# A change to a kernel

A Trainium2 kernel in raw Bass. Each change is traced through the code before it is run; then its result is given, and at the end why.

## The inputs

From the reference program:

~~~python
kernel_name = 'mk_flamingo_gated_d1_seqx_r4_ed6da2'
~~~

The reference program's inputs, by name, type and shape:

~~~text
x: float32 [8, 512, 512]
ctx_2048: float32 [8, 1601, 512]
g_xattn: float32 [1]
g_ffn: float32 [1]
L0_xattn_wq: float32 [512, 512]
L0_xattn_bq: float32 [512]
L0_xattn_wkv: float32 [1024, 512]
L0_xattn_bkv: float32 [1024]
L0_xattn_wp: float32 [512, 512]
L0_xattn_bp: float32 [512]
L0_ffn_gate_w: float32 [32, 512]
L0_ffn_gate_bias: float32 [32]
L0_ffn_w1: float32 [32, 512, 256]
L0_ffn_w2: float32 [32, 256, 512]
L0_ffn_w3: float32 [32, 512, 256]
L0_ffn_shared_gate: float32 [512, 512]
L0_ffn_shared_up: float32 [512, 512]
L0_ffn_shared_down: float32 [512, 512]
~~~

## The kernel

This version passes the check below. Parts that the changes do not touch are left out, as marked.

~~~python
from contextlib import ExitStack
import concourse.bass as bass
from concourse import mybir
FP32, FP16, BF16, I32, U32 = (mybir.dt.float32, mybir.dt.float16, mybir.dt.bfloat16,
                              mybir.dt.int32, mybir.dt.uint32)
ALU = mybir.AluOpType
ACT = mybir.ActivationFunctionType
X_AXIS = mybir.AxisListType.X
B, N, D = 8, 512, 512
M = 1601
HEADS, DH = 16, 32
P = 128
TT = N // P
DC = D // P
KT = (M + P - 1) // P
GROUPS, GH = 4, 4
PIECES = 4
PIECE = [M // PIECES + (1 if i < M % PIECES else 0) for i in range(PIECES)]
PIECE_AT = [sum(PIECE[:i]) for i in range(PIECES)]
PAIRS = PIECES // 2
MAX_WIDE = [max(PIECE[2 * i:2 * i + 2]) for i in range(PAIRS)]
MAX_AT = [(PIECE_AT[2 * i], PIECE_AT[2 * i + 1] + PIECE[2 * i + 1] - MAX_WIDE[i]) for i in range(PAIRS)]
E, TOPK, EGROUPS, EPG, CAP, F, FS = 32, 4, 4, 8, 128, 256, 512
TOK = B * N
FSC, FC = FS // P, F // P
KSPLIT = 3 * DH
# ... lines 27 to 29 left out
CT_SLOTS = 3
SBANKS, NBANKS, HALVES = 2, 4, 3
# ... lines 32 to 38 left out
O_SCALE, O_ROUND, O_CLIP, O_INT, O_TURN, Y_AT = 3, (4, 5), (5, 6), (7, 8), 9, 10
H_STATS, H_STD, H_RSTD, H_NORM, LATE_HEADS = 0, 1, 2, (3, 4), 10
HALF_TILES = (range(TT // 2), range(TT // 2, TT))
# ... lines 42 to 47 stand in the diff
    return min(P, M - t * P)
def group(b, g):
    return b * GROUPS + g
def step_of(b, g, kt):
    return group(b, g) * KT + kt
def adds_before(s):
    return (s // KT) * len(POOL_STEPS) + POOL_STEPS.index(s % KT)
def key_tiles(b, g):
    return [("k", b, g, i) for i in range(PIECES)]
# ... lines 57 to 62 left out
def lead_tiles(b, g, kt):
    nb, ng = (b, g + 1) if g + 1 < GROUPS else (b + 1, 0)
# ... lines 65 to 67 left out
def fill_tiles(b, g, kt):
    nb, ng = (b, g + 1) if g + 1 < GROUPS else (b + 1, 0)
# ... lines 70 to 78 left out
    if g == 0 and b:
        tiles += [("v", b, t) for t in V_AT if V_AT[t] == kt]
        tiles += head_tiles(b - 1, GROUPS - 1) if kt == 2 else []
# ... lines 82 to 89 left out
    if g == GROUPS - 1 and b + 1 < B:
# ... lines 91 to 94 left out
def first_tiles():
    order = []
    for t in range(KT):
        order.append(("ctxT", 0, t))
        if values_after(t) is not None:
            order.append(("v", 0, values_after(t)))
    left = [("v", 0, t) for t in range(KT) if ("v", 0, t) not in order]
    return order + key_tiles(0, 0) + x_tiles(0) + [("q", 0, 0)] + left + max_tiles(0, 0) + [("maxT", 0, 0)]
# ... lines 103 to 115 stand in the diff
    def __init__(self):
        order = [("setup", name, c) for name in ("wqT", "wpT", "wkT", "wvT") for c in range(DC)]
        order += [("setup", "gateT"), ("setup", "swp")]
        order += first_tiles()
        for at in steps():
            order += lead_tiles(*at) + fill_tiles(*at)
        order += head_tiles(B - 1, GROUPS - 1) + [("hT", 0, c) for c in range(DC)] + [("logits", 0)]
        for f in range(B):
            order += ffn_tiles(f)
        order += [("hgT", 0)]
        for e in range(E):
            order += [("eg", e), ("eu", e)] + ([("hgT", e + 1)] if e + 1 < E else []) + [("ey", e)]
        assert len(set(order)) == len(order)
        self.banks, self.count, self.before = {}, {}, {}
        uses, held, at = [0] * NBANKS, [None] * NBANKS, 0
        for key in order:
# ... lines 132 to 142 left out
    def last_bank(self, *key):
        return self.banks[key][-1]
    def done(self, *key):
        return self.count[key]
class Steps:
    def __init__(self, engine, sem, wait_carrier=None):
        self.engine, self.sem, self.wait_carrier = engine, sem, wait_carrier
# ... lines 150 to 159 left out
def build(nc, x, ctx_in, g_xattn, g_ffn, wq, bq, wkv, bkv, wp, bp, gate_w, gate_bias, w1, w2, w3,
# ... lines 161 to 163 left out
    h_scr = nc.dram_tensor("h_rows", [TOK + CAP, D], FP32).ap()
    h_v = h_scr[0:TOK, :].rearrange("(b t p) d -> b p t d", p=P, t=TT)
    x1_scr = nc.dram_tensor("x1_rows", [TOK, D], FP32).ap()
    x1_v = x1_scr.rearrange("(b t p) d -> b p t d", p=P, t=TT)
    slot_scr = nc.dram_tensor("slot_rows", [CAP * E, 2], FP32).ap()
    slot_v = slot_scr.rearrange("(c e) w -> c e w", e=E)
# ... lines 170 to 172 left out
    ring = Ring()
    ctx = ExitStack()
    with ctx:
        def sb(name, shape, dt):
            return ctx.enter_context(nc.sbuf_tensor(name, shape, dt))
        def sem(name):
            return ctx.enter_context(nc.semaphore(name))
# ... lines 180 to 187 left out
        wqT = sb("wqT", [P, DC, D], BF16)
        wpT = sb("wpT", [P, DC, D], BF16)
        wkv_hi = sb("wkv_hi", [P, 2, DC, D], FP16)
        wkv_lo = sb("wkv_lo", [P, 2, DC, D], FP16)
# ... lines 192 to 195 left out
        swp_row = sb("swp_row", [P, D], FP32)
        bp_row = sb("bp_row", [P, D], FP32)
        bv_row = sb("bv_row", [P, D], FP32)
# ... lines 199 to 201 left out
        xin = sb("xin", [P, TT, D], FP32)
        work = sb("work", [P, TT, D], FP32)
        q_int = sb("q_int", [P, TT, D], BF16)
        qT_int = sb("qT_int", [P, DC, N], BF16)
        oT_int = sb("oT_int", [P, DC, N], BF16)
# ... lines 207 to 215 left out
        sx_row = sb("sx_row", [P, N], FP32)
        ctx_raw = sb("ctx_raw", [P, CT_SLOTS, D], FP32)
        ctx_hi_flat = sb("ctx_hi", [P, DC * M], FP16)
        ctx_hi = ctx_hi_flat[:, :].rearrange("p (c m) -> p c m", c=DC)
        ctx_lo_flat = sb("ctx_lo", [P, DC * M], FP16)
        ctx_lo = ctx_lo_flat[:, :].rearrange("p (c m) -> p c m", c=DC)
        v_sb = sb("v_sb", [P, KT, D], FP32)
        qf = sb("qf", [P, N], FP32)
        zero_rows = qf
        q_hi = sb("q_hi", [P, N], FP16)
        q_lo = sb("q_lo", [P, N], FP16)
        k_hi = sb("k_hi", [P, M], FP16)
# ... lines 228 to 234 stand in the diff
        probs = sb("probs", [P, HALVES, GH, N], FP32)
        oT_sb = sb("oT_sb", [P, N], FP32)
        sum_sb = sb("sum_sb", [P, N], FP32)
        gate_raw = sum_sb[0:E, :]
        prob_acc = sb("prob_acc", [P, GH, N], FP32)
        rsum = sb("rsum", [P, TT, GH], FP32)
# ... lines 241 to 247 stand in the diff
        picked = v_sb[:, 9, :].rearrange("p (t k e) -> p t k e", t=TT, k=TOPK)
        scores, biased, masked, cum = (v_sb[:, 10, i * TT * E:(i + 1) * TT * E].rearrange("p (t e) -> p t e", t=TT)
                                       for i in range(4))
        top8 = v_sb[:, 11, 0:TT * E].rearrange("p (t q e) -> p t q e", t=TT, q=EGROUPS)
# ... lines 252 to 259 left out
        eidxf = sb("eidxf", [P, TT, TOPK], FP32)
        chosen = sb("chosen", [P, TT, E], BF16)
        carry = sb("carry", [P, E], FP32)
        pos = sb("pos", [P, TT, TOPK], FP32)
        over = sb("over", [P, TT, TOPK], FP32)
        slotf = sb("slotf", [P, TT, TOPK], FP32)
        slot = sb("slot", [P, TT, TOPK], I32)
        wk = sb("wk", [P, TT, TOPK], FP32)
        wsum = sb("wsum", [P, TT], FP32)
        wrec = sb("wrec", [P, TT], FP32)
        payload = sb("payload", [P, TT, TOPK, 2], FP32)
        slot_init = sb("slot_init", [P, E, 2], FP32)
        payload_i = payload[:, :, :, :].bitcast(I32)
        token = sb("token", [P, TT, TOPK], FP32)
# ... lines 274 to 284 stand in the diff
        e_y = [p_sb[:, 4 + u, :] for u in range(2)]
        e_act = p_sb[:, 6, :].rearrange("p (u f n) -> p u f n", u=2, f=FC)
        e_sig, e_gsil = p_sb[:, 7, 0:FC * P], p_sb[:, 7, FC * P:2 * FC * P]
        e_slots = slot_init
# ... lines 289 to 296 left out
        shared_in = sem("shared_in")
# ... lines 298 to 300 left out
        bank_full = [sem(f"bank_full{i}") for i in range(NBANKS)]
# ... lines 302 to 336 left out
        probs_ready = sem("probs_ready")
# ... lines 338 to 340 left out
        heads_copied = sem("heads_copied")
        sums_copied = sem("sums_copied")
        h_ready = sem("h_ready")
        h_out = sem("h_out")
        x1_out = sem("x1_out")
        h_back = sem("h_back")
        x1_back = sem("x1_back")
        scores_read = sem("scores_read")
        sig_ready = sem("sig_ready")
        chosen_ready = sem("chosen_ready")
        act_ready = sem("act_ready")
        out_ready = sem("out_ready")
        out_written = sem("out_written")
# ... lines 354 to 360 stand in the diff
        e_act_ready = sem("e_act_ready")
        e_y_ready = sem("e_y_ready")
        rows_added = [sem(f"rows_added{h}") for h in range(2)]
        block = ctx.enter_context(nc.Block())
        def full(eng, *key):
            eng.wait_ge(bank_full[ring.last_bank(*key)], ring.done(*key))
            return r_ps[ring.bank(*key)]
        def free_of(*key):
            return bank_free[ring.last_bank(*key)]
        def wait_read(eng, *key):
            eng.wait_ge(free_of(*key), ring.done(*key))
        @block.sync
        def _(sp):
            w_v = {"wq": wq.rearrange("(r p) d -> p r d", p=P), "wp": wp.rearrange("(r p) d -> p r d", p=P),
                   "wk": wkv[0:D, :].rearrange("(r p) d -> p r d", p=P),
                   "wv": wkv[D:2 * D, :].rearrange("(r p) d -> p r d", p=P)}
            sp.dma_start(probs[:, 0], w_v["wq"]).then_inc(raw_w_in[0], DMA)
            sp.dma_start(probs[:, 1], w_v["wp"]).then_inc(raw_w_in[1], DMA)
            for dst, src in ((bq_col, bq), (bk_col, bkv[0:D])):
                sp.dma_start(dst[:, :], src.rearrange("(r p) -> p r", p=P), allow_slow_non_contiguous=True).then_inc(small_in, DMA)
            for dst, src in ((bp_row, bp), (bv_row, bkv[D:2 * D]), (gbias, gate_bias)):
                sp.dma_start(dst[:, :], src.rearrange("(o n) -> o n", o=1).to_broadcast([P, src.shape[0]])
                             ).then_inc(small_in, DMA)
            for i, g_ in enumerate((g_xattn, g_ffn)):
# ... lines 385 to 388 left out
            sp.dma_start(probs[:, 0], w_v["wk"]).then_inc(raw_w_in[0], DMA)
            sp.wait_ge(w_int_ready, 2)
            sp.dma_start(probs[:, 1], w_v["wv"]).then_inc(raw_w_in[1], DMA)
# ... lines 392 to 394 left out
            sp.dma_start(slot_v, slot_init[:, :, :]).then_inc(rows_init, DMA)
            def context_in(b, t):
                last = (b, t - CT_SLOTS) if t >= CT_SLOTS else (b - 1, t - CT_SLOTS + KT - (KT % CT_SLOTS))
                if t >= CT_SLOTS:
                    key = ("ctxT", b, t - CT_SLOTS)
                    sp.wait_ge(bank_full[ring.last_bank(*key)], ring.done(*key))
                elif b:
                    key = ("ctxT", b - 1, max(u for u in range(KT) if u % CT_SLOTS == t))
                    sp.wait_ge(bank_full[ring.last_bank(*key)], ring.done(*key))
                sp.dma_start(ctx_raw[0:rows(t), t % CT_SLOTS, :], ctx_in[b, t * P:t * P + rows(t), :]
                             ).then_inc(ctx_raw_in[t % CT_SLOTS], DMA)
            def stack_queries(b, g, heads):
                sp.wait_ge(q_split, group(b, g) + 1)
                for j in heads:
                    src = slice(j * DH, (j + 1) * DH)
                    for k, part in enumerate((q_hi, q_hi, q_lo)):
                        sp.dma_start(q_stack[k * DH:(k + 1) * DH, g % 2, j, :], part[src, :]).then_inc(stack_in[j], DMA)
            def stack_keys(b, g, heads):
                wait_read(sp, "k", b, g, PIECES - 1)
                for j in heads:
                    src = slice(j * DH, (j + 1) * DH)
                    for k, part in enumerate((k_hi, k_lo, k_hi)):
                        sp.dma_start(k_stack[k * DH:(k + 1) * DH, g % 2, j, :], part[src, :]).then_inc(stack_in[j], DMA)
# ... lines 418 to 426 left out
            def maxima_turned(b, g):
                sp.wait_ge(max_row_ready, group(b, g) + 1)
                sp.dma_start(q_stack[KSPLIT:KSPLIT + 1, g % 2, :, :].rearrange("o j n -> o (j n)"),
                             max_row[:, :]).then_inc(max_in, DMA)
            def rows_out(b):
                sp.wait_ge(h_ready, (b + 1) * TT)
                sp.dma_start(h_v[b], work[:, :, :]).then_inc(h_out, DMA)
                sp.dma_start(x1_v[b], xin[:, :, :]).then_inc(x1_out, DMA)
            for t in range(KT):
                if t == 1:
                    sp.dma_start(xin[:, :, :], x_v[0]).then_inc(x_in, DMA)
# ... lines 438 to 440 left out
            for b in range(B):
                for g in range(GROUPS):
                    if g == 0 and b:
                        sp.wait_ge(x_quantised, (b + 1) * TT)
                        sp.dma_start(xin[:, :, :], x_v[b - 1]).then_inc(x_again, DMA)
                    nb, ng = (b, g + 1) if g + 1 < GROUPS else (b + 1, 0)
# ... lines 447 to 450 left out
                    if g == 1 and b + 1 < B:
                        sp.wait_ge(x_quantised, (b + 1) * TT)
                        if b:
                            sp.wait_ge(x1_out, b * DMA)
                        sp.dma_start(xin[:, :, :], x_v[b + 1]).then_inc(x_in, DMA)
                        for t in range(CT_SLOTS):
                            context_in(b + 1, t)
                    if g == 2 and b + 1 < B:
                        for t in range(CT_SLOTS, KT):
# ... lines 460 to 502 stand in the diff
        def _(pe):
            def open_tile(*key):
                for k, count in ring.before[key]:
                    pe.wait_ge(bank_free[k], count)
                return r_ps[ring.bank(*key)]
            def close(last, *key):
                last.then_inc(bank_full[ring.last_bank(*key)], 1)
            pe.wait_ge(consts_ready, 1)
            for w, name in enumerate(("wqT", "wpT")):
# ... lines 512 to 517 left out
            for w, name in enumerate(("wkT", "wvT")):
                pe.wait_ge(raw_w_in[w], 2 * DMA)
                for c in range(DC):
                    ps = open_tile("setup", name, c)
                    for r in range(4):
                        last = nc.tensor.transpose(ps[:, r * P:(r + 1) * P], probs[:, w, r, c * P:(c + 1) * P], ident[:, :])
# ... lines 524 to 539 left out
            def tile(key):
# ... lines 541 to 590 left out
                elif kind == "max":
# ... lines 592 to 596 left out
                    for ps, at in zip(r_ps[ring.bank(*key):], MAX_AT[i]):
                        last = nc.tensor.matmul(ps[:, 0:w], q_stack[0:KSPLIT, g % 2, j, qt * P:(qt + 1) * P],
                                                k_stack[0:KSPLIT, g % 2, j, at:at + w], start=True, stop=True)
# ... lines 600 to 618 left out
                elif kind == "y":
# ... lines 620 to 622 left out
                    ps = open_tile(*key)
                    for c in range(DC):
                        last = nc.tensor.matmul(ps[:, :], oT_int[:, c, t * P:(t + 1) * P], wpT[:, c, :],
                                                start=(c == 0), stop=(c == DC - 1))
                elif kind == "hT":
                    c = key[2]
                    pe.wait_ge(h_back, (b + 1) * DMA)
                    ps = open_tile(*key)
                    for t in range(TT):
                        last = nc.tensor.transpose(ps[:, t * P:(t + 1) * P], h_in[b % 2][:, t, c * P:(c + 1) * P], ident[:, :])
                elif kind == "logits":
                    for c in range(DC):
                        wait_read(pe, "hT", b, c)
                    ps = open_tile(*key)
                    for t in range(TT):
                        for c in range(DC):
                            last = nc.tensor.matmul(ps[:, t * E:(t + 1) * E], hT[:, c, t * P:(t + 1) * P], gateT[:, c, :],
                                                    start=(c == 0), stop=(c == DC - 1))
                elif kind in ("gate", "up"):
                    wt, f = (sg if kind == "gate" else su), key[2]
                    ps = open_tile(*key)
                    for c in range(DC):
                        last = nc.tensor.matmul(ps[:, :], wt[:, c, f * P:(f + 1) * P], hT[:, c, :],
                                                start=(c == 0), stop=(c == DC - 1))
                elif kind == "cum":
# ... lines 648 to 653 left out
                elif kind == "total":
# ... lines 655 to 657 left out
                elif kind == "down":
                    t = key[2]
                    pe.wait_ge(act_ready, b * FSC + FSC)
                    ps = open_tile(*key)
                    for f in range(FSC):
                        last = nc.tensor.matmul(ps[:, :], actT[:, f, t * P:(t + 1) * P], sd[:, f, :],
                                                start=(f == 0), stop=(f == FSC - 1))
                close(last, *key)
            def scores_of(s, g, j):
# ... lines 667 to 670 left out
                if s * GH + j >= SBANKS:
                    pe.wait_ge(probs_ready, s * GH + j - SBANKS + 1)
                nc.tensor.matmul(s_ps[j % SBANKS][0:w, :], k_stack[:, g % 2, j, kt * P:kt * P + w],
                                 q_stack[:, g % 2, j, :], start=True, stop=True).then_inc(scores_ready, 1)
            def heads_of(s):
# ... lines 676 to 681 left out
                pe.wait_ge(probs_ready, s * GH + GH)
# ... lines 683 to 723 left out
            last_step = step_of(B - 1, GROUPS - 1, KT - 1)
            heads_of(last_step)
            sums_of(last_step)
            accumulated_sums(B * GROUPS - 1)
            for key in head_tiles(B - 1, GROUPS - 1) + [("hT", 0, c) for c in range(DC)] + [("logits", 0)]:
                tile(key)
            pe.wait_ge(shared_in, 3 * DMA)
# ... lines 731 to 733 left out
            def rows_transposed(e):
                pe.wait_ge(e_rows_in[e % UN], (e // UN + 1) * DMA)
                ps = open_tile("hgT", e)
                for c in range(DC):
                    last = nc.tensor.transpose(ps[:, c * P:(c + 1) * P], e_rows[e % UN][:, c * P:(c + 1) * P], ident[:, :])
# ... lines 739 to 760 stand in the diff
        def _(act):
            act.wait_ge(small_in, 8 * DMA)
            act.wait_ge(rounder_ready, 1)
            nc.scalar.activation(tanhs[:, :], tanhs[:, :], ACT.Tanh).then_inc(tanh_ready, 1)
            for w, name in enumerate(("wqT", "wpT")):
                dst = (wqT, wpT)[w]
                for c in range(DC):
                    ps = full(act, "setup", name, c)[:, :].bitcast(BF16)
                    nc.scalar.copy(dst[:, c, :], ps[:, 0:D]).then_inc(free_of("setup", name, c), 1)
            for w, name in enumerate(("wkT", "wvT")):
                for c in range(DC):
                    ps = full(act, "setup", name, c)
                    nc.scalar.copy(wkv_hi[:, w, c, :], ps[:, :]).then_inc(w_hi_ready, 1)
            ps = full(act, "setup", "gateT")
            nc.scalar.copy(gateT[:, :, :].rearrange("p c e -> p (c e)"), ps[:, 0:DC * E]).then_inc(free_of("setup", "gateT"), 1)
            def deviations(ready, count, done):
                act.wait_ge(ready, count)
                nc.scalar.activation(std[:, :], mv[:, :, 1], ACT.Sqrt, bias=eps[:, :]).then_inc(done, 1)
            def normalised(dst, tiles, ready, count, done):
                act.wait_ge(ready, count)
                for t in tiles:
                    nc.scalar.activation(dst[:, t, :], xin[:, t, :], ACT.Identity, scale=rstd[:, t:t + 1],
                                         bias=shift[:, t:t + 1]).then_inc(done, 1)
            def rounded(src, tiles, ready, count, done):
                act.wait_ge(ready, count)
                for t in tiles:
                    nc.scalar.activation(src[:, t, :], src[:, t, :], ACT.Identity, scale=inv[:, t:t + 1],
                                         bias=rounder[:, 0:1]).then_inc(done, 1)
            def integers(src, tiles, ready, count, done):
                for t in tiles:
                    act.wait_ge(ready, count + t + 1)
                    nc.scalar.activation(q_int[:, t, :], src[:, t, :], ACT.Identity, bias=rounder[:, 1:2]).then_inc(done, 1)
# ... lines 793 to 808 left out
            def h_part(b, at):
                if at == H_STD:
                    deviations(h_var_ready, b + 1, h_std_ready)
                for half, tiles in enumerate(HALF_TILES):
                    if at == H_NORM[half]:
                        normalised(work, tiles, h_rstd_ready, b + 1, h_ready)
            def tile(key):
                kind, b = key[0], key[1]
                if kind == "ctxT":
                    t = key[2]
                    w = rows(t)
                    ps = full(act, *key)
                    nc.scalar.copy(ctx_hi[:, :, t * P:t * P + w],
                                   ps[:, :].rearrange("p (c m) -> p c m", c=DC)[:, :, 0:w]).then_inc(ctx_hi_ready, 1)
                elif kind == "k":
                    g, i = key[2:]
                    at, w = PIECE_AT[i], PIECE[i]
                    if i == 0 and group(b, g):
                        for j in range(GH):
                            act.wait_ge(stack_in[j], group(b, g) * 6 * DMA)
                    ps = full(act, *key)
                    nc.scalar.activation(k_hi[:, at:at + w], ps[:, 0:w], ACT.Identity,
                                         bias=bk_col[:, g:g + 1]).then_inc(k_hi_ready, 1)
                elif kind == "maxT":
                    ps = full(act, *key)
                    nc.scalar.mul(max_row[:, :], ps[0:GH * TT, 0:P], -1.0).then_inc(max_row_ready, 1)
                    act.wait_ge(max_row_ready, group(b, key[2]) + 1)
                    act.sem_inc(free_of(*key), 1)
                elif kind == "xT":
                    ps = full(act, *key)[:, :].bitcast(BF16)
                    nc.scalar.copy(qT_int[:, key[2], :], ps[:, 0:N]).then_inc(free_of(*key), 1)
                elif kind == "sx":
                    ps = full(act, *key)
                    nc.scalar.copy(sx_row[:, :], ps[:, :]).then_inc(free_of(*key), 1)
                elif kind == "oiT":
                    ps = full(act, *key)[:, :].bitcast(BF16)
                    nc.scalar.copy(oT_int[:, key[2], :], ps[:, 0:N]).then_inc(free_of(*key), 1)
                elif kind == "hT":
                    ps = full(act, *key)
                    nc.scalar.copy(hT[:, key[2], :], ps[:, :]).then_inc(free_of(*key), 1)
                elif kind == "logits":
                    if b:
                        act.wait_ge(scores_read, b)
                    ps = full(act, *key)
                    nc.scalar.activation(scores[:, :, :].rearrange("p t e -> p (t e)"), ps[:, 0:TT * E],
                                         ACT.Sigmoid).then_inc(free_of(*key), 1)
                elif kind == "gate":
                    f = b * FSC + key[2]
                    ps = full(act, *key)
                    if f:
                        act.wait_ge(act_ready, f)
                    nc.scalar.activation(sig[:, :], ps[:, :], ACT.Sigmoid).then_inc(sig_ready, 1)
            def exp_of(s, j):
# ... lines 862 to 869 left out
                nc.scalar.activation(probs[0:w, slot, j, :], s_ps[j % SBANKS][0:w, :], ACT.Exp).then_inc(probs_ready, 1)
# ... lines 871 to 916 left out
            for e in range(E):
                ps = full(act, "eg", e)
                nc.scalar.activation(e_sig[:, :], ps[:, 0:FC * P], ACT.Sigmoid).then_inc(e_sig_ready, 1)
# ... lines 920 to 922 left out
        def _(dve):
# ... lines 924 to 952 left out
            for w, scale in enumerate((swq, swp)):
# ... lines 954 to 957 left out
                quantise(probs[:, w], scale).then_inc(w_int_ready, 1)
# ... lines 959 to 979 left out
            def inverse_std(done, n, ready):
                dve.wait_ge(done, n)
# ... lines 982 to 985 left out
            def clip_rows(src, tiles, ready, count, done):
                for t in tiles:
                    dve.wait_ge(ready, count + t + 1)
                    V.tensor_scalar(src[:, t, :], src[:, t, :], ROUND + 127.0, ROUND - 127.0, ALU.min, ALU.max).then_inc(done, 1)
# ... lines 990 to 1007 left out
            def h_part(b, at):
                if at == H_STATS:
                    step.settle()
                    variances(h_var_ready)
                elif at == H_RSTD:
                    inverse_std(h_std_ready, b + 1, h_rstd_ready)
            def tile(key):
# ... lines 1015 to 1023 left out
                elif kind == "v":
# ... lines 1025 to 1027 left out
                    V.tensor_tensor(v_sb[0:w, t, :], ps[0:w, :], bv_row[0:w, :], ALU.add).then_inc(free_of(*key), 1)
# ... lines 1029 to 1044 left out
                elif kind == "k":
                    g, i = key[2:]
                    at, w = PIECE_AT[i], PIECE[i]
                    dve.wait_ge(k_hi_ready, group(b, g) * PIECES + i + 1)
# ... lines 1049 to 1062 left out
                elif kind == "y":
# ... lines 1064 to 1070 left out
                    step.mark(V.tensor_tensor(xin[:, t, :], xin[:, t, :], work[:, t, :], ALU.add))
            def heads_out(b, g):
                if g == 0 and b:
                    dve.wait_ge(h_out, b * DMA)
# ... lines 1075 to 1079 left out
                for t in range(TT):
                    last = V.tensor_tensor(
                        work[:, t, g * P:(g + 1) * P].rearrange("p (j d) -> p j d", j=GH),
# ... lines 1083 to 1092 left out
            for b, g, kt in steps():
# ... lines 1094 to 1098 left out
                    o_part(b - 1, kt)
                if g == 1 and b:
                    h_part(b - 1, kt)
# ... lines 1102 to 1108 stand in the diff
                step.settle()
                step.carry_wait()
                for t in range(TT):
                    for q in range(EGROUPS):
                        step.mark(V.max(top8[:, t, q, :], biased[:, t, q * EPG:(q + 1) * EPG]))
                step.settle()
                step.mark(V.tensor_tensor(gsum[:, :, 0:EGROUPS], top8[:, :, :, 0], top8[:, :, :, 1], ALU.add))
                step.settle()
                step.carry_wait()
                for t in range(TT):
                    step.mark(V.max(gtop[:, t, :], gsum[:, t, :]))
                step.settle()
                step.carry_wait()
# ... lines 1122 to 1128 stand in the diff
                    step.mark(V.tensor_tensor(geq[:, :, k, :], lane[:, 0:EGROUPS].unsqueeze(1).to_broadcast([P, TT, EGROUPS]),
                                              gidxf[:, :, k:k + 1].to_broadcast([P, TT, EGROUPS]), ALU.is_equal))
                step.settle()
                step.mark(V.tensor_tensor(gmask[:, :, :], geq[:, :, 0, :], geq[:, :, 1, :], ALU.add))
                step.settle()
                step.mark(V.tensor_tensor(masked[:, :, :].rearrange("p t (q e) -> p (t q) e", q=EGROUPS),
                                          biased[:, :, :].rearrange("p t (q e) -> p (t q) e", q=EGROUPS),
                                          gmask[:, :, :].rearrange("p t q -> p (t q)").unsqueeze(2).to_broadcast([P, TT * EGROUPS, EPG]),
                                          ALU.mult))
                step.settle()
                step.carry_wait()
                for t in range(TT):
                    step.mark(V.max(etop[:, t, :], masked[:, t, :]))
                step.settle()
                step.carry_wait()
# ... lines 1144 to 1150 stand in the diff
                    step.mark(V.tensor_tensor(onehot[:, t, :, :], lane[:, :].unsqueeze(1).to_broadcast([P, TOPK, E]),
                                              eidxf[:, t, :].unsqueeze(2).to_broadcast([P, TOPK, E]), ALU.is_equal))
                step.settle()
                with nc.allow_low_precision("counts of 0 and 1") if hasattr(nc, "allow_low_precision") else ExitStack():
                    V.tensor_reduce(out=chosen[:, :, :], in_=onehot[:, :, :, :].rearrange("p t k e -> p t e k"),
                                    op=ALU.add, axis=X_AXIS).then_inc(chosen_ready, 1)
                for t in range(TT):
                    step.mark(V.tensor_tensor(picked[:, t, :, :], onehot[:, t, :, :],
# ... lines 1159 to 1165 stand in the diff
                step.settle()
                step.mark(V.tensor_scalar(wsum[:, :], wsum[:, :], 1e-20, None, ALU.add))
                step.settle()
                step.mark(V.reciprocal(wrec[:, :], wsum[:, :]))
                step.settle()
                dve.wait_ge(payload_free, f + 1)
# ... lines 1172 to 1178 stand in the diff
                V.tensor_tensor(gsil[:, :], pg[:, :], sig[:, :], ALU.mult).then_inc(free_of("gate", f, c), 1)
                wait_read(dve, "gate", f, c)
                if f and c == 0:
                    full(dve, "down", f - 1, TT - 1)
                pu = full(dve, "up", f, c)
# ... lines 1184 to 1218 stand in the diff
                step.settle()
# ... lines 1220 to 1227 stand in the diff
            for e in range(E):
                u = e % UN
                dve.wait_ge(e_sig_ready, e + 1)
                pg = r_ps[ring.bank("eg", e)]
                V.tensor_tensor(e_gsil[:, :], pg[:, 0:FC * P], e_sig[:, :], ALU.mult).then_inc(free_of("eg", e), 1)
                wait_read(dve, "eg", e)
                pu = full(dve, "eu", e)
                V.tensor_tensor(e_act[:, u % 2, :, :].rearrange("p f n -> p (f n)"), pu[:, 0:FC * P], e_gsil[:, :], ALU.mult
# ... lines 1236 to 1238 left out
                dve.wait_ge(e_slots_in, DMA)
# ... lines 1240 to 1242 left out
                ps = full(dve, "ey", e)
                V.tensor_scalar(e_y[u % 2][:, :], ps[:, :], e_slots[:, e, 1:2], tanhs[:, 1:2], ALU.mult, ALU.mult
                                ).then_inc(e_y_ready, 1)
                dve.wait_ge(e_y_ready, e + 1)
                dve.sem_inc(free_of("ey", e), 1)
        @block.gpsimd
        def _(pool):
# ... lines 1250 to 1271 left out
            def add_probs(s):
# ... lines 1273 to 1276 left out
                for j in range(GH):
                    pool.wait_ge(probs_ready, s * GH + j + 1)
# ... lines 1279 to 1281 left out
                    else:
                        pool.wait_ge(probs_added, (n - 1) * GH + j + 1)
                        last = G.tensor_tensor(prob_acc[:, j, :], prob_acc[:, j, :], probs[:, slot, j, :], ALU.add)
                    last.then_inc(probs_added, 1)
            def add_bias(b):
                pool.wait_ge(x_again, (b + 1) * DMA)
                for t in range(TT):
                    last = G.tensor_tensor(xin[:, t, :], xin[:, t, :], bp_row[:, :], ALU.add)
# ... lines 1290 to 1292 left out
            for b, g, kt in steps():
                if kt in POOL_STEPS:
                    add_probs(step_of(b, g, kt))
# ... lines 1296 to 1298 left out
            for f in range(B):
# ... lines 1300 to 1305 left out
                step.mark(G.tensor_scalar(token[:, :, :], token[:, :, :], float(N), None, ALU.add))
                pool.wait_ge(route_ready, f + 1)
                step.carry_wait()
                for t in range(TT):
                    for k in range(TOPK):
                        G.indirect_dma_start(out=slot_scr, out_offset=bass.IndirectOffsetOnAxis(ap=slot[:, t, k:k + 1], axis=0),
                                             in_=payload[:, t, k, :], in_offset=None, bounds_check=E * CAP - 1,
                                             oob_is_err=False).then_inc(slots_written, DMA)
# ... lines 1314 to 1324 stand in the diff
                                     bounds_check=TOK + CAP - 1, oob_is_err=True).then_inc(e_rows_in[e % UN], DMA)
            def add_rows(e):
                pool.wait_ge(e_y_ready, e + 1)
                for h in range(2):
# ... lines 1329 to 1331 left out
                    G.indirect_dma_start(out=out,
                                         out_offset=bass.IndirectOffsetOnAxis(ap=e_slots[:, e, 0:1].bitcast(I32), axis=0),
                                         in_=e_y[e % 2][:, h * HALF:(h + 1) * HALF], in_offset=None, element_offset=h * HALF,
                                         bounds_check=TOK + CAP - 1, oob_is_err=True,
# ... lines 1336 to 1341 stand in the diff
                add_rows(e)
            for h in range(2):
# ... lines 1344 to 1347 left out
def kernel(**inputs):
# ... lines 1349 to 1357 left out
    out = nc.dram_tensor("out_rows", (TOK + CAP, D), FP32, kind="ExternalOutput").ap()
    by = dict(zip(_INS, args))
# ... lines 1360 to 1364 left out
    return r.results[0]["out_rows"][0:TOK].reshape(B, N, D)
~~~

## The check

Each version is built for the chip and then run in the instruction-level simulator with its race detector on. The run must end, and the outputs must be finite and agree with the reference within bounds. A version can fail by a data race, a semaphore race, a deadlock, NaN or inf, wrong values, a read of memory that it has not written, or a refusal by the build. The simulator fills memory that was never written with NaN and refuses most reads of bytes that still belong to an earlier tile. The race detector takes semaphore waits and drains, with what follows from them, as order. Queue order serves between TensorE's matmuls and transposes, except in the row-tile case below; on another engine it does not order a compute instruction's write after an earlier compute instruction's read, whatever the distance. It also counts as data races, when nothing orders them, two engines on one PSUM bank and 32-partition quadrant, reads included; two matmuls from different row tiles of one tiling mode into one bank and quadrant; and two Pool instructions in which different Q7 cores both read or both write the same 16 partitions, the cores being counted from each operand's start partition. A wait on an engine's compute instruction covers its earlier compute instructions. Most reads of SBUF or PSUM bytes last written under another tensor's name are refused, padding included.

## Change 1, to the kernel above

~~~diff
--- before.py
+++ after.py
@@ -42,6 +42,7 @@
 FIRST_X = 1
 UN = 4
 AHEAD = UN - 1
+HOMES, EARLY_HOMES, FREE_HOMES = 9, 7, 5
 HALF = D // 2
 DMA = 16
 def rows(t):
@@ -103,13 +104,13 @@
 def gate_tiles(f):
     return [(name, f, c) for c in range(FSC) for name in ("gate", "up")]
 def ffn_tiles(f):
-    order = gate_tiles(f)
+    gates = gate_tiles(f)
+    order = gates[0:4] + [("cum", f), ("total", f)] + gates[4:]
     if f == 0:
         order += [("oiT", B - 1, c) for c in range(DC)] + [("y", B - 1, t) for t in range(TT)]
-    order += [("cum", f), ("total", f)]
-    order += [("hT", f + 1, c) for c in range(DC)] if f + 1 < B else []
-    order += [("down", f, t) for t in range(TT)]
-    return order + ([("logits", f + 1)] if f + 1 < B else [])
+    if f + 1 < B:
+        order += [("hT", f + 1, c) for c in range(DC)] + [("logits", f + 1)]
+    return order + [("down", f, t) for t in range(TT)]
 def steps():
     return [(b, g, kt) for b in range(B) for g in range(GROUPS) for kt in range(KT)]
 class Ring:
@@ -228,7 +229,8 @@
         k_lo = sb("k_lo", [P, M], FP16)
         k_flat = sb("k_flat", [P, 2 * GH * M], FP16)
         k_stack = k_flat[0:KSPLIT + 1, :].rearrange("p (r j m) -> p r j m", r=2, j=GH)
-        q_stack = sb("q_stack", [KSPLIT + 1, 2, GH, N], FP16)
+        q_stack_full = sb("q_stack", [P, 2, GH, N], FP16)
+        q_stack = q_stack_full[0:KSPLIT + 1, :, :, :]
         piece_max = sb("piece_max", [P, GH * TT, PIECES], FP32)
         row_max = sb("row_max", [P, GH * TT], FP32)
         max_row = sb("max_row", [GH * TT, P], FP16)
@@ -241,7 +243,7 @@
         hT, actT = probs[:, 0], probs[:, 1]
         sg, su, sd = (k_flat[:, i * 2 * DC * FS:(i + 1) * 2 * DC * FS].bitcast(FP32).rearrange("p (c n) -> p c n", c=DC)
                       for i in range(3))
-        h_in = (prob_acc[:, :, :], probs[:, 2])
+        h_in = (ctx_lo_flat[:, 0:2 * TT * D].bitcast(FP32).rearrange("p (t d) -> p t d", t=TT), probs[:, 2])
         x1_in = (v_sb[:, 0:TT, :], v_sb[:, TT:2 * TT, :])
         sig, gsil = oT_sb, sum_sb
         onehot = v_sb[:, 8, :].rearrange("p (t k e) -> p t k e", t=TT, k=TOPK)
@@ -274,11 +276,25 @@
         def part(buf, first, count, pattern, **sizes):
             return buf[:, first:first + count, :].rearrange(pattern, **sizes)
         w_len = DC * F
-        homes = [c[:, 0:6 * w_len].bitcast(FP32) for c in (ctx_hi_flat, ctx_lo_flat)]
-        homes += [v_sb[:, i * 6:i * 6 + 6, :].rearrange("p a n -> p (a n)") for i in range(2)]
-        e_w1 = [h[:, 0:w_len].rearrange("p (c f) -> p c f", c=DC) for h in homes]
-        e_w3 = [h[:, w_len:2 * w_len].rearrange("p (c f) -> p c f", c=DC) for h in homes]
-        e_w2 = [h[:, 2 * w_len:3 * w_len].rearrange("p (f d) -> p f d", f=FC) for h in homes]
+        def blocks_of(flat, numbers):
+            return [flat[:, i * 2 * w_len:(i + 1) * 2 * w_len].bitcast(FP32) for i in numbers]
+        free_blocks = blocks_of(ctx_hi_flat, range(3)) + blocks_of(ctx_lo_flat, [2])
+        for split in (wkv_hi, wkv_lo):
+            free_blocks += blocks_of(split[:, :, :, :].rearrange("p w c n -> p (w c n)"), range(2))
+        free_blocks += blocks_of(q_stack_full[:, :, :, :].rearrange("p r j n -> p (r j n)"), range(2))
+        for turned in (wqT, qT_int):
+            free_blocks += blocks_of(turned[:, :, :].rearrange("p c n -> p (c n)"), [0])
+        free_blocks += [prob_acc[:, 2 * i:2 * i + 2, :].rearrange("p j n -> p (j n)") for i in range(2)]
+        free_blocks += [ctx_raw[:, 0:2, :].rearrange("p s n -> p (s n)")]
+        late_blocks = [rows_[:, 2 * i:2 * i + 2, :].rearrange("p t n -> p (t n)") for rows_ in (xin, work) for i in range(2)]
+        for turned in (wpT, oT_int):
+            late_blocks += blocks_of(turned[:, :, :].rearrange("p c n -> p (c n)"), [0])
+        v_blocks = [v_sb[:, 2 * i:2 * i + 2, :].rearrange("p a n -> p (a n)") for i in range(6)]
+        homes = free_blocks + late_blocks + v_blocks
+        assert len(free_blocks) == 3 * FREE_HOMES and len(homes) == 3 * HOMES
+        e_w1 = [h.rearrange("p (c f) -> p c f", c=DC) for h in homes[0::3]]
+        e_w3 = [h.rearrange("p (c f) -> p c f", c=DC) for h in homes[1::3]]
+        e_w2 = [h.rearrange("p (f d) -> p f d", f=FC) for h in homes[2::3]]
         p_sb = probs[:, :, :, :].rearrange("p a b n -> p (a b) n")
         e_rows = [p_sb[:, 0, :], p_sb[:, 1, :], oT_sb[:, :], sum_sb[:, :]]
         e_rowsT = part(p_sb, 2, 2, "p u (c n) -> p u c n", c=DC)
@@ -354,7 +370,7 @@
         route_ready = sem("route_ready")
         slots_written = sem("slots_written")
         payload_free = sem("payload_free")
-        e_w_in = [sem(f"e_w_in{u}") for u in range(UN)]
+        e_w_in = [sem(f"e_w_in{u}") for u in range(HOMES)]
         e_slots_in = sem("e_slots_in")
         e_rows_in = [sem(f"e_rows_in{u}") for u in range(UN)]
         e_sig_ready = sem("e_sig_ready")
@@ -460,43 +476,58 @@
                             context_in(b + 1, t)
                     if nb < B:
                         maxima_turned(nb, ng)
-            def ffn_in(f):
+            def h_in_of(f):
                 if f >= 2:
                     key = ("hT", f - 2, DC - 1)
                     sp.wait_ge(bank_full[ring.last_bank(*key)], ring.done(*key))
+                sp.wait_ge(h_out, (f + 1) * DMA)
+                sp.dma_start(h_in[f % 2], h_v[f]).then_inc(h_back, DMA)
+            def x1_in_of(f):
+                if f >= 2:
                     sp.wait_ge(out_written, (f - 1) * DMA)
-                sp.wait_ge(h_out, (f + 1) * DMA)
                 sp.wait_ge(x1_out, (f + 1) * DMA)
-                sp.dma_start(h_in[f % 2], h_v[f]).then_inc(h_back, DMA)
                 sp.dma_start(x1_in[f % 2], x1_v[f]).then_inc(x1_back, DMA)
+            def shared_weights_in(wt, src):
+                sp.dma_start(wt[:, :, :], src.rearrange("(c p) n -> p c n", p=P)).then_inc(shared_in, DMA)
             sp.wait_ge(x_quantised, B * TT)
             sp.dma_start(xin[:, :, :], x_v[B - 1]).then_inc(x_again, DMA)
+            key = ("k", B - 1, GROUPS - 1, PIECES - 1)
+            sp.wait_ge(bank_full[ring.last_bank(*key)], ring.done(*key))
+            h_in_of(0)
+            sp.wait_ge(probs_ready, step_of(B - 1, GROUPS - 1, 0) * GH)
+            shared_weights_in(sg, shared_gate)
             sp.wait_ge(acc_summed, B * GROUPS)
-            ffn_in(0)
-            for wt, src in ((sg, shared_gate), (su, shared_up), (sd, shared_down)):
-                sp.dma_start(wt[:, :, :], src.rearrange("(c p) n -> p c n", p=P)).then_inc(shared_in, DMA)
+            shared_weights_in(su, shared_up)
+            h_in_of(1)
+            shared_weights_in(sd, shared_down)
+            for f in range(2):
+                x1_in_of(f)
             rows_out(B - 1)
             def expert_weights_in(e):
-                u = e % UN
+                u = e % HOMES
                 sp.dma_start(e_w1[u], w1_v[e]).then_inc(e_w_in[u], DMA)
                 sp.dma_start(e_w3[u], w3_v[e]).then_inc(e_w_in[u], DMA)
                 sp.dma_start(e_w2[u], w2_v[e]).then_inc(e_w_in[u], DMA)
             for f in range(B):
-                if f + 1 < B:
-                    ffn_in(f + 1)
-                if f == B - 2:
-                    expert_weights_in(0)
-                    expert_weights_in(1)
+                if 2 <= f + 1 < B:
+                    h_in_of(f + 1)
+                    x1_in_of(f + 1)
+                if f == 1:
+                    sp.wait_ge(h_out, B * DMA)
+                    sp.wait_ge(x1_out, B * DMA)
+                if 1 <= f <= EARLY_HOMES:
+                    expert_weights_in(f - 1)
+                if f == B - 1:
+                    sp.wait_ge(slots_written, B * TT * TOPK * DMA)
+                    sp.dma_start(e_slots[:, :, :], slot_v).then_inc(e_slots_in, DMA)
                 sp.wait_ge(out_ready, f + 1)
                 sp.dma_start(out_v[f], x1_in[f % 2]).then_inc(out_written, DMA)
             sp.wait_ge(out_written, B * DMA)
             sp.wait_ge(route_ready, B)
-            expert_weights_in(2)
-            expert_weights_in(3)
-            sp.wait_ge(slots_written, B * TT * TOPK * DMA)
-            sp.dma_start(e_slots[:, :, :], slot_v).then_inc(e_slots_in, DMA)
-            for e in range(UN, E):
-                key = ("ey", e - UN)
+            for e in range(EARLY_HOMES, HOMES):
+                expert_weights_in(e)
+            for e in range(HOMES, E):
+                key = ("ey", e - HOMES)
                 sp.wait_ge(bank_full[ring.last_bank(*key)], ring.done(*key))
                 expert_weights_in(e)
         @block.tensor
@@ -739,22 +770,22 @@
                 close(last, "hgT", e)
             rows_transposed(0)
             for e in range(E):
-                u = e % UN
-                pe.wait_ge(e_w_in[u], (e // UN + 1) * 3 * DMA)
+                u = e % HOMES
+                pe.wait_ge(e_w_in[u], (e // HOMES + 1) * 3 * DMA)
                 wait_read(pe, "hgT", e)
                 for name, wt in (("eg", e_w1), ("eu", e_w3)):
                     ps = open_tile(name, e)
                     for f in range(FC):
                         for c in range(DC):
                             last = nc.tensor.matmul(ps[:, f * P:(f + 1) * P], wt[u][:, c, f * P:(f + 1) * P],
-                                                    e_rowsT[:, u % 2, c, :], start=(c == 0), stop=(c == DC - 1))
+                                                    e_rowsT[:, e % 2, c, :], start=(c == 0), stop=(c == DC - 1))
                     close(last, name, e)
                 if e + 1 < E:
                     rows_transposed(e + 1)
                 pe.wait_ge(e_act_ready, e + 1)
                 ps = open_tile("ey", e)
                 for f in range(FC):
-                    last = nc.tensor.matmul(ps[:, :], e_act[:, u % 2, f, :], e_w2[u][:, f, :],
+                    last = nc.tensor.matmul(ps[:, :], e_act[:, e % 2, f, :], e_w2[u][:, f, :],
                                             start=(f == 0), stop=(f == FC - 1))
                 close(last, "ey", e)
         @block.scalar
@@ -1102,7 +1133,7 @@
             heads_out(B - 1, GROUPS - 1)
             for at in (O_SCALE,) + O_CLIP:
                 o_part(B - 1, at)
-            def scores_in_groups():
+            def scores_in_groups(f):
                 wait_read(dve, "logits", f)
                 step.mark(V.tensor_tensor(biased[:, :, :], scores[:, :, :],
                                           gbias[:, :].unsqueeze(1).to_broadcast([P, TT, E]), ALU.add))
@@ -1122,7 +1153,7 @@
                 for t in range(TT):
                     step.mark(V.max_index(gidx[:, t, :], gtop[:, t, :], gsum[:, t, :]))
                 step.settle()
-            def best_groups_and_experts():
+            def best_groups_and_experts(f):
                 step.mark(V.tensor_copy(gidxf[:, :, :], gidx[:, :, 0:2]))
                 step.settle()
                 for k in range(2):
@@ -1144,7 +1175,7 @@
                 for t in range(TT):
                     step.mark(V.max_index(eidx[:, t, :], etop[:, t, :], masked[:, t, :]))
                 step.settle()
-            def expert_masks():
+            def expert_masks(f):
                 step.mark(V.tensor_copy(eidxf[:, :, :], eidx[:, :, 0:TOPK]))
                 step.settle()
                 for t in range(TT):
@@ -1159,7 +1190,7 @@
                                               scores[:, t, :].unsqueeze(1).to_broadcast([P, TOPK, E]), ALU.mult))
                 step.settle()
                 dve.sem_inc(scores_read, 1)
-            def expert_weights():
+            def expert_weights(f):
                 step.mark(V.tensor_reduce(out=wk[:, :, :], in_=picked[:, :, :, :], op=ALU.add, axis=X_AXIS))
                 step.settle()
                 step.mark(V.tensor_reduce(out=wsum[:, :], in_=wk[:, :, :], op=ALU.add, axis=X_AXIS))
@@ -1172,7 +1203,7 @@
                 for t in range(TT):
                     step.mark(V.tensor_scalar(payload[:, t, :, 1], wk[:, t, :], wrec[:, t:t + 1], 2.0, ALU.mult, ALU.mult))
                 step.settle()
-            def swiglu(c):
+            def swiglu(f, c):
                 n = f * FSC + c + 1
                 dve.wait_ge(sig_ready, n)
                 pg = r_ps[ring.bank("gate", f, c)]
@@ -1184,35 +1215,24 @@
                 V.tensor_tensor(actT[:, c, :], pu[:, :], gsil[:, :], ALU.mult).then_inc(act_ready, 1)
                 dve.wait_ge(act_ready, n)
                 dve.sem_inc(free_of("up", f, c), 1)
-            def add_shared(t):
+            def add_shared(f, t):
                 ps = full(dve, "down", f, t)
                 x1 = x1_in[f % 2]
                 V.scalar_tensor_tensor(out=x1[:, t, :], in0=ps[:, :], scalar=tanhs[:, 1:2], in1=x1[:, t, :],
                                        op0=ALU.mult, op1=ALU.add).then_inc(free_of("down", f, t), 1)
-            for f in range(B):
-                for c, part in enumerate((scores_in_groups, best_groups_and_experts, expert_masks, expert_weights)):
-                    swiglu(c)
-                    part()
-                if f == 0:
-                    for t in range(TT):
-                        tile(("y", B - 1, t))
-                    for at in (H_STATS, H_RSTD):
-                        h_part(B - 1, at)
+            def slots_of_experts(f):
                 ps = full(dve, "cum", f)
                 V.tensor_tensor(cum[:, :, :], ps[:, 0:TT * E].rearrange("p (t e) -> p t e", t=TT),
                                 carry[:, :].unsqueeze(1).to_broadcast([P, TT, E]), ALU.add).then_inc(free_of("cum", f), 1)
                 wait_read(dve, "cum", f)
                 ps = full(dve, "total", f)
                 V.tensor_tensor(carry[:, :], ps[:, 0:E], carry[:, :], ALU.add).then_inc(free_of("total", f), 1)
-                dve.wait_ge(x1_back, (f + 1) * DMA)
                 for t in range(TT):
                     step.mark(V.tensor_tensor(picked[:, t, :, :], onehot[:, t, :, :],
                                               cum[:, t, :].unsqueeze(1).to_broadcast([P, TOPK, E]), ALU.mult))
                 step.settle()
-                add_shared(0)
                 step.mark(V.tensor_reduce(out=pos[:, :, :], in_=picked[:, :, :, :], op=ALU.add, axis=X_AXIS))
                 step.settle()
-                add_shared(1)
                 step.mark(V.tensor_scalar(over[:, :, :], pos[:, :, :], float(CAP), float(2 * E * CAP), ALU.is_ge, ALU.mult))
                 step.mark(V.scalar_tensor_tensor(out=slotf[:, :, :], in0=pos[:, :, :], scalar=float(E), in1=eidxf[:, :, :],
                                                  op0=ALU.mult, op1=ALU.add))
@@ -1220,8 +1240,24 @@
                 if f:
                     dve.wait_ge(payload_free, f + 1)
                 V.tensor_tensor(slot[:, :, :], slotf[:, :, :], over[:, :, :], ALU.add).then_inc(route_ready, 1)
-                for t in range(2, TT):
-                    add_shared(t)
+            routing = (scores_in_groups, best_groups_and_experts, expert_masks, expert_weights)
+            for part in routing:
+                part(0)
+            for f in range(B):
+                for c in range(FSC):
+                    swiglu(f, c)
+                    if c == FSC // 2 - 1:
+                        slots_of_experts(f)
+                if f == 0:
+                    for t in range(TT):
+                        tile(("y", B - 1, t))
+                    for at in (H_STATS, H_RSTD):
+                        h_part(B - 1, at)
+                dve.wait_ge(x1_back, (f + 1) * DMA)
+                for t in range(TT):
+                    if f + 1 < B:
+                        routing[t](f + 1)
+                    add_shared(f, t)
                 for t in range(TT):
                     wait_read(dve, "down", f, t)
                 dve.sem_inc(out_ready, 1)
@@ -1314,11 +1350,12 @@
                 pool.wait_ge(slots_written, (f + 1) * TT * TOPK * DMA)
                 pool.sem_inc(payload_free, 1)
             pool.wait_ge(h_out, B * DMA)
-            pool.wait_ge(out_written, B * DMA)
             pool.wait_ge(e_slots_in, DMA)
+            pool.wait_ge(act_ready, B * FSC)
             def gather(e):
-                key = ("ey", e - UN) if e >= UN else ("down", B - 1, TT - 1)
-                pool.wait_ge(bank_full[ring.last_bank(*key)], ring.done(*key))
+                if e >= UN:
+                    key = ("ey", e - UN)
+                    pool.wait_ge(bank_full[ring.last_bank(*key)], ring.done(*key))
                 step.carry_wait()
                 G.indirect_dma_start(out=e_rows[e % UN][:, :], out_offset=None, in_=h_scr,
                                      in_offset=bass.IndirectOffsetOnAxis(ap=e_slots[:, e, 0:1].bitcast(I32), axis=0),
@@ -1336,6 +1373,7 @@
                                          compute_op=ALU.add).then_inc(rows_added[h], DMA)
             for e in range(AHEAD):
                 gather(e)
+            pool.wait_ge(out_written, B * DMA)
             for e in range(E):
                 if e + AHEAD < E:
                     gather(e + AHEAD)
~~~

### Trace

1. The hunks in order.
 - Constants: HOMES=9, EARLY_HOMES=7, FREE_HOMES=5.
 - `ffn_tiles`: cum/total move after four gate/up tiles, and logits(f+1) moves before down(f).
 - `q_stack` becomes rows 0:97 of a 128-row tensor.
 - `h_in[0]` moves from `prob_acc` to `ctx_lo_flat`.
 - Nine weight homes are cut from old buffers; `e_w_in` has nine semaphores.
 - SP: `ffn_in` is split, shared weights and early expert weights load sooner, the `e_slots` load moves.
 - PE: `u = e % HOMES`, with `e % 2` for the rows and activations.
 - DVE: routing of f+1 runs among the down adds; slots are found after two swiglus.
 - Pool: the first gathers need `act_ready`, and the `out_written` wait moves below them.

2. Do the homes fit? `w_len` = 4·256 = 1024 fp32, or 2048 two-byte elements. `ctx_hi_flat` has 4·1601 = 6404 elements, and three blocks use 6144. `ctx_lo_flat` block 2 is 4096:6144, while `h_in[0]` is 0:2·4·512 = 0:4096, so they are disjoint. Free blocks: 3+1+4+2+2+2+1 = 15 = 3·5. Late: 4+2 = 6; `v_sb`: 6. The total is 27 = 3·9, so the asserts hold. Every view stays under its own tensor name, and DMA writes all 128 partitions before PE reads. The 97-row `q_stack` already reserved its bytes on all partitions, so the widening costs no space.

3. Are the old contents of early homes finished with? `expert_weights_in(0)` runs at f=1, after the waits for the last k tile, `acc_summed` and `out_ready` 1, and after `sp.wait_ge(h_out, B * DMA)` and `sp.wait_ge(x1_out, B * DMA)`. Home 0 is ctx_hi; homes 1–3 are ctx_lo block 2, wkv, q_stack, wqT and qT_int; home 4 is prob_acc and ctx_raw. Their last readers on PE precede hT 0 and the shared tiles, whose results DVE consumed before `out_ready`. Home 5 (xin, half of work) loads at f=6 and home 6 (work, wpT, oT_int) at f=7. The last rows went out by DMA, both waited for, and `rows_out(B-1)` followed `h_ready`, which is after tile y. These are ordered.

4. Homes 7 and 8 are `v_sb` 0:6 and 6:12, over x1_in, onehot, picked, scores and top8. They load after `sp.wait_ge(out_written, B * DMA)` and `sp.wait_ge(route_ready, B)`. The last slot computation is the last reader of the routing rows, and its increment is `route_ready` 8. For e ≥ 9 the load waits for `("ey", e - HOMES)`, the last user of that home, and PE waits for (e//9+1)·48.

5. Is the early `sg` load too early? It writes k_flat elements 0:4096. k_stack half 0 spans 0:6404, half 1 starts at 6404, and group (7,3) uses half 1. The wait is `probs_ready` ≥ 31·13·4 = 1612, so every score of group (7,2) has been read by exp, and max tiles of that group came earlier. `su` spans 4096:8192 and waits for `acc_summed`. PE needs `shared_in` 3·16. This closes.

6. `h_in_of(0)` writes ctx_lo after k(7,3) piece 3 is full, and the value tiles of batch 7 lie earlier on PE. `h_in_of(1)` writes probs[:,2] after `acc_summed` reaches 32. The increment of `acc_summed` is in left-out lines; the printed `heads_of(last_step)` and `accumulated_sums` follow one another on PE, and the same wait guarded x1_in over `v_sb` before.

7. Two loads now share `h_back`, with PE waiting for 16 and then 32. Can the second meet the first wait? On the chip, the Trainium skill's DMA page warns that two DMAs in flight on one semaphore can fill each other's count. The check's treatment is best read from the old `x1_back`: `ffn_in(1)` there followed only `h_ready`, `h_out` and `x1_out`, none of which follows DVE's wait for `x1_back` 16. The same SP queue thus had two loads outstanding against that wait, and that version passes. Here both loads are again SP increments to one counter, so the pattern is equivalent for the detector, but it remains a risk. From f=2 on, `h_in_of` comes after `out_ready`(f−1), which needed logits of the preceding tile.

8. Does DVE deadlock with PE? For f=0, PE does gate0, up0, gate1, up1, cum, total, the rest, oiT, y, hT 1, logits 1, down. DVE does routing(0), whose logits(0) are already in; then swiglu 0, 1, slots, swiglu 2, 3, y, statistics, and then waits for logits(1) before down. The order is the same on both. ACT's `scores_read` wait for logits(1) is 1, given by `expert_masks(0)` before the loop. hT 1 needs `h_back` 32, issued without waiting on DVE. ACT's loop is left out; gates, oiT, hT, logits keep their relative order in its kinds.

9. Does `payload_free` stop it? `expert_weights(f+1)` waits for f+2; Pool's increment for f follows `route_ready` f+1, which `slots_of_experts(f)` already gave. At f=0 the wait for 1 has its earlier increment in left-out lines, and the old code met the same wait before any `route_ready`. `slot` is rewritten only after the same count.

10. Overwrites by routing f+1: `chosen` is rewritten after DVE waited for cum(f) and total(f), its PE readers. `onehot` and `eidxf` are read in slots(f), and `step.settle()` covers them. `scores` is rewritten by ACT only after `scores_read` f+1. `picked` is reused after settles. For the last f, `if f + 1 < B` skips routing.

11. SP on the last trip: f=7 waits for 8·4·4·16 = 2048 on `slots_written`, then loads e_slots, then waits for `out_ready` 8. Scatters need `route_ready` 8, given in mid-swiglu, and x1(7) was issued at f=6. No cycle appears.

12. Early gathers write p_sb 0 and 1 (hT) and oT_sb (`sig`). `act_ready` ≥ 32 means the last up tile was read, so every gate/up matmul reading hT is done, and the gsil read of sig too. actT is p_sb 4:8, untouched by gathers while down(7) still reads it. sum_sb is gathered at e=3, later. `add_rows` stays behind `pool.wait_ge(out_written, B * DMA)`.

13. PE's `e % 2` equals its old `(e % UN) % 2` and DVE's, since UN = 4, so e_rowsT and e_act agree across engines.

14. Nothing found breaks an order, a shape or a space limit. The riskiest new access is the early gather into hT, closed by `pool.wait_ge(act_ready, B * FSC)`; the remaining doubt is the shared `h_back` counter and the left-out ACT loop. The version is expected to pass.

Verdict before the run: it passes the check (chance of passing: 80 in 100).

### Result

The version failed with a semaphore race.

~~~text
SemaphoreRace: PE (I-16377) waits for semaphore $164 h_back >= 16, which can be met by SP (I-1327) (incremented it to 16) and also by SP (I-1333) (incremented it to 32): on hardware the wait may pass after either.
~~~

## Trying a fix

PE waits `h_back` >= 16 for hT 0. I-1327 is the load of `h_in_of(0)`, bringing 16; I-1333 is that of `h_in_of(1)`, bringing 32. Step 7 weighed this pair and dismissed it. The change issues `h_in_of(1)` before `rows_out(B - 1)`. Formerly `ffn_in(1)` followed that call's wait for `h_ready` 32, which needs y tiles that PE computes after its `h_back` wait. Now nothing between the loads waits for PE's wait or the first completion, so parts of both can fill 16. `x1_in_of(0)` and `x1_in_of(1)`, issued back to back, make the same slip against DVE's wait for `x1_back` 16. Each increment must follow those counted before it. An SP wait inside each helper supplies this and leaves both counters' readers unchanged.

~~~diff
--- before.py
+++ after.py
@@ -482,4 +482,6 @@
                     sp.wait_ge(bank_full[ring.last_bank(*key)], ring.done(*key))
                 sp.wait_ge(h_out, (f + 1) * DMA)
+                if f:
+                    sp.wait_ge(h_back, f * DMA)
                 sp.dma_start(h_in[f % 2], h_v[f]).then_inc(h_back, DMA)
             def x1_in_of(f):
@@ -487,4 +489,6 @@
                     sp.wait_ge(out_written, (f - 1) * DMA)
                 sp.wait_ge(x1_out, (f + 1) * DMA)
+                if f:
+                    sp.wait_ge(x1_back, f * DMA)
                 sp.dma_start(x1_in[f % 2], x1_v[f]).then_inc(x1_back, DMA)
             def shared_weights_in(wt, src):
~~~

Load f now starts only after f loads have brought `h_back` or `x1_back` to 16·f, so its increment follows everything a reader's lower wait counts. Each SP wait depends only on loads already issued, so it adds no cycle, and no semaphore or space is added. The early order of loads remains. The chief risk is a second fault in the new homes or the moved routing, hidden by this first message. Chance of passing: 82 in 100.

The patched version passed the check.

The check reports no race with both SP waits in place; the run was not made on a chip. It does not show that the `x1_back` hunk was needed, since no run tested it alone. "Each increment must follow those counted before it" is too strong: one ordered after the wait is safe too. The patch cures the fault but keeps the first two loads of each counter from overlapping. From f = 2 the `h_back` wait is redundant; waits before the two f = 1 calls alone would be narrower (not run).

## Why change 1 failed

The rule is the check's: an increment that a wait for at least a count did not count is safe when ordered after the wait, or after the increments that the wait counted. Before the change, the first held for `h_back`, through `rows_out(B - 1)`. The SP waits now supply the second.

A chip could be harmed. The Trainium skill's DMA page says that two DMAs in flight on one semaphore can fill each other's count, so PE could transpose stale bytes of `h_in[0]` (not run).

The trace in hindsight. Step 7 reached the fault and dismissed it: "so the pattern is equivalent for the detector". It judged `h_back` by the old `x1_back` and never traced the old `h_back`, which had its order from `rows_out(B - 1)` standing before `ffn_in(1)`.

The old `x1_back` was no counterexample either. Its first load was issued before the three shared loads, and PE waits `pe.wait_ge(shared_in, 3 * DMA)` before the gate tiles, on which the last `h_ready` depends. A DMA's semaphore increment lands after the earlier writes of its DMA engine, so this likely put the first load's increments before the second load (not run). In the new order `x1_in_of` follows all three shared loads, so that cover is gone too; the patched version puts an SP wait in its place. The step also cited the page's warning and then set it aside.

To carry over. When a change issues a DMA earlier on a semaphore that another load also raises, trace for that very semaphore whether the second issue still follows the wait for the first, or the first load's completion; a sibling semaphore that passed may be ordered by a different chain.
